# A change to a kernel

A Trainium2 kernel in Tile for eight cores. Each change is traced through the code before it is run; then its result is given, and at the end why.

## The inputs

From the reference program:

~~~python
kernel_name = 'mk_adj_resnorm_d4_adj_r2_5aefa1'
~~~

The reference program's inputs, by name, type and shape, before any split over the cores:

~~~text
x: bfloat16 [64, 128, 256]
adj: bfloat16 [64, 128, 128]
L0_gnn_W1: bfloat16 [512, 256]
L0_gnn_b1: bfloat16 [512]
L0_gnn_gamma: bfloat16 [512]
L0_gnn_beta: bfloat16 [512]
L0_gnn_W2: bfloat16 [256, 512]
L0_gnn_b2: bfloat16 [256]
L1_gnn_W_qk: bfloat16 [128, 256]
L1_gnn_W_v: bfloat16 [256, 256]
L2_gnn_Wv: bfloat16 [256, 256]
L2_gnn_bv: bfloat16 [256]
L2_gnn_aw: bfloat16 [512, 1]
L2_gnn_ab: bfloat16 [1]
L2_gnn_Wk: bfloat16 [3, 256, 256]
L2_gnn_bk: bfloat16 [3, 256]
L3_gnn_w: bfloat16 [256, 256]
L3_gnn_a: bfloat16 [256]
~~~

## The kernel

This version passes the check below.

~~~python
import concourse.bass as bass
import concourse.tile as tile
from concourse import mybir
from concourse.libnrt import (
    PhysicalAddress,
    get_dma_mask_from_physical,
    logical_to_physical_core_id,
)
from concourse.masks import make_identity
from concourse.replica_groups import CoreAddress
BF = mybir.dt.bfloat16
F16 = mybir.dt.float16
F32 = mybir.dt.float32
ALU = mybir.AluOpType
ACT = mybir.ActivationFunctionType
AX = mybir.AxisListType
EIGHT = ("core_a", "core_b", "hbm")
NG = 8
PAIRS = 4
D = 256
EPS = 1e-5
def input_shard_spec():
    return {"x": (EIGHT, None, None), "adj": (EIGHT, None, None)}
def _route_to_rank0(arm):
    node = arm.pa.node_id
    base = arm.logical - arm.logical % 8
    me = arm.pa.phys
    peer = logical_to_physical_core_id(base, node)
    addr = CoreAddress.from_physical(peer)
    return addr.pnc, addr.rid, get_dma_mask_from_physical(me, peer)
def kernel(tc, ins, outs):
    nc = tc.nc
    out = outs[0]
    V, S, G, T = nc.vector, nc.scalar, nc.gpsimd, nc.tensor
    import contextlib
    with contextlib.ExitStack() as st:
        cpool = st.enter_context(tc.sbuf_pool(name="const", bufs=1))
        gpool = st.enter_context(tc.sbuf_pool(name="graphs", bufs=1))
        wk = st.enter_context(tc.sbuf_pool(name="work", bufs=4))
        sm = st.enter_context(tc.sbuf_pool(name="small", bufs=8))
        ps = st.enter_context(tc.psum_pool(name="ps", bufs=8))
        def bank(shape, dt=F32):
            return ps.tile(shape, dt, tag="ps", name="ps")
        adj = gpool.tile([128, NG, 128], BF, name="adj")
        x = gpool.tile([128, NG, D], BF, name="x")
        adj_d = ins["adj"][:, :, :].rearrange("g c e -> c g e")
        x_d = ins["x"][:, :, :].rearrange("g c d -> c g d")
        w1 = cpool.tile([128, 4, 256], BF, name="w1")
        w2 = cpool.tile([128, 2, 512], BF, name="w2")
        gcol = cpool.tile([128, 4], BF, name="gcol")
        bcol = cpool.tile([128, 4], BF, name="bcol")
        b1c = cpool.tile([128, 4], BF, name="b1c")
        b2bc = cpool.tile([128, 256], BF, name="b2bc")
        wqk = cpool.tile([128, 256], BF, name="wqk")
        wv1 = cpool.tile([128, 2, 256], BF, name="wv1")
        wv2 = cpool.tile([128, 2, 256], BF, name="wv2")
        bvc = cpool.tile([128, 2], BF, name="bvc")
        awc = cpool.tile([128, 4], BF, name="awc")
        ab = cpool.tile([128, 1], BF, name="ab")
        wkk = cpool.tile([128, 3, 2, 256], BF, name="wkk")
        bk = cpool.tile([128, 256], BF, name="bk")
        w3 = cpool.tile([128, 2, 256], BF, name="w3")
        a3c = cpool.tile([128, 2], BF, name="a3c")
        def col(name, n):
            ap = ins[name][:] if len(ins[name].shape) == 1 else ins[name][:, :].rearrange("a b -> (a b)")
            return ap.rearrange("(k p) -> p k", p=128)
        def row(name, n):
            return ins[name][:].rearrange("(o n) -> o n", o=1).broadcast_to((128, n))
        for q in range(PAIRS):
            (nc.sync, nc.scalar)[q % 2].dma_start(out=adj[:, 2 * q:2 * q + 2, :], in_=adj_d[:, 2 * q:2 * q + 2, :])
            if q == 1:
                nc.sync.dma_start(out=x[:, 0:2, :], in_=x_d[:, 0:2, :])
                nc.scalar.dma_start(out=w1[:], in_=ins["L0_gnn_W1"][:, :].rearrange("(k p) d -> p k d", p=128))
        nc.sync.dma_start(out=w2[:], in_=ins["L0_gnn_W2"][:, :].rearrange("(k p) h -> p k h", p=128))
        nc.sync.dma_start(out=b1c[:], in_=col("L0_gnn_b1", 512))
        nc.sync.dma_start(out=gcol[:], in_=col("L0_gnn_gamma", 512))
        nc.sync.dma_start(out=bcol[:], in_=col("L0_gnn_beta", 512))
        nc.sync.dma_start(out=b2bc[:], in_=row("L0_gnn_b2", 256))
        nc.sync.dma_start(out=x[:, 2:4, :], in_=x_d[:, 2:4, :])
        nc.sync.dma_start(out=wqk[:], in_=ins["L1_gnn_W_qk"][:, :])
        nc.sync.dma_start(out=wv1[:], in_=ins["L1_gnn_W_v"][:, :].rearrange("(k p) d -> p k d", p=128))
        nc.sync.dma_start(out=x[:, 4:8, :], in_=x_d[:, 4:8, :])
        nc.sync.dma_start(out=wv2[:], in_=ins["L2_gnn_Wv"][:, :].rearrange("(k p) d -> p k d", p=128))
        nc.sync.dma_start(out=awc[:], in_=col("L2_gnn_aw", 512))
        nc.sync.dma_start(out=bvc[:], in_=col("L2_gnn_bv", 256))
        nc.sync.dma_start(out=ab[:], in_=row("L2_gnn_ab", 1))
        nc.sync.dma_start(out=w3[:], in_=ins["L3_gnn_w"][:, :].rearrange("(k p) o -> p k o", p=128))
        nc.sync.dma_start(out=a3c[:], in_=col("L3_gnn_a", 256))
        nc.sync.dma_start(out=wkk[:], in_=ins["L2_gnn_Wk"][:, :, :].rearrange("l (k p) o -> p l k o", p=128))
        V.memset(bk[:], 0.0)
        nc.sync.dma_start(out=bk[0:3, :], in_=ins["L2_gnn_bk"][:, :])
        psp = nc.sync.partition_id()
        idb = cpool.tile([128, 128], BF, name="idb")
        idh = cpool.tile([128, 128], F16, name="idh")
        idf = cpool.tile([128, 128], F32, name="idf")
        id2 = cpool.tile([128, 128], F16, name="id2")
        ones = cpool.tile([128, 128], BF, name="ones")
        onesf = cpool.tile([128, 128], F32, name="onesf")
        mhalf = cpool.tile([128, 8], F32, name="mhalf")
        make_identity(nc, idf[:])
        V.tensor_copy(idb[:], idf[:])
        V.tensor_copy(idh[:], idf[:])
        V.tensor_scalar(id2[:], idf[:], 2.0, None, op0=ALU.mult)
        V.memset(ones[:], 1.0)
        V.memset(onesf[:], 1.0)
        V.memset(mhalf[:], -0.5)
        def flat(t):
            return t.rearrange("p a b -> p (a b)")
        def scopy(o, i):
            S.copy(o, i)
        def spread(c):
            return c.broadcast_to((128, 128))
        vcopy = V.tensor_copy
        adjT = gpool.tile([128, NG, 128], BF, name="adjT")
        hT = gpool.tile([128, NG, 128], BF, name="hT")
        hN = gpool.tile([128, NG, 128], BF, name="hN")
        pT = gpool.tile([128, NG, 128], BF, name="pT")
        ra = gpool.tile([128, NG], F32, name="ra")
        def adjacency(q):
            gs = slice(2 * q, 2 * q + 2)
            pa = bank([128, 2, 128], BF)
            for i in range(2):
                T.transpose(pa[:, i, :], adj[:, 2 * q + i, :], idb[:])
            V.tensor_scalar(hN[:, gs, :], adj[:, gs, :], 0.0, None, op0=ALU.not_equal)
            V.tensor_scalar(hT[:, gs, :], pa[:], 0.0, None, op0=ALU.not_equal)
            scopy(adjT[:, gs, :], pa[:])
            yield
            pd = bank([128, 512])
            pdv = pd[:, 256:262].rearrange("p (a b) -> p a b", a=3)
            for i in range(2):
                g = 2 * q + i
                T.matmul(pd[:, 256 + i:257 + i], lhsT=hN[:, g, :], rhs=ones[:, 0:1], start=True, stop=True)
                T.matmul(pd[:, 258 + i:259 + i], lhsT=hT[:, g, :], rhs=adjT[:, g, 0:1], start=True, stop=True)
                T.matmul(pd[:, 260 + i:261 + i], lhsT=adjT[:, g, :], rhs=ones[:, 0:1], start=True, stop=True)
            yield
            gt = sm.tile([128, 2, 2], F32, name="gt")
            sf = sm.tile([128, 2, 2], F32, name="sf")
            bd = sm.tile([128, 2, 2], F32, name="bd")
            V.tensor_scalar(sf[:], pdv[:, 0:2, :], 1e-37, None, op0=ALU.max)
            V.tensor_scalar(gt[:], pdv[:, 0:2, :], 0.0, None, op0=ALU.is_gt)
            V.reciprocal(sf[:], sf[:])
            V.tensor_tensor(bd[:], sf[:], gt[:], op=ALU.mult)
            scopy(ra[:, gs], pdv[:, 2, :])
            yield
            for i in range(2):
                T.matmul(pd[:, 128 * i:128 * i + 128], lhsT=spread(bd[:, 1, i:i + 1]), rhs=idf[:], start=True, stop=True)
            hb = wk.tile([128, 2, 128], BF, name="hb", bufs=2)
            for i in range(2):
                V.scalar_tensor_tensor(hb[:, i, :], hT[:, 2 * q + i, :], bd[:, 0, i:i + 1], pd[:, 128 * i:128 * i + 128],
                                       op0=ALU.mult, op1=ALU.mult)
            yield
            for i in range(2):
                T.matmul(pd[:, 256 + 128 * i:384 + 128 * i], lhsT=hT[:, 2 * q + i, :], rhs=hb[:, i, :], start=True, stop=True)
            scopy(flat(pT[:, gs, :]), pd[:, 256:512])
            yield
        def transpose_into(dst, blocks, ident, dt, copy):
            p = bank([128, len(blocks), 128], dt)
            for i, b in enumerate(blocks):
                T.transpose(p[:, i, :], b, ident[:])
            copy(dst, flat(p[:]))
        w1T = cpool.tile([128, 2, 512], BF, name="w1T")
        w2T = cpool.tile([128, 4, 257], F16, name="w2T")
        w2r = cpool.tile([128, 4, 256], BF, name="w2r")
        w2g = cpool.tile([128, 4, 256], F16, name="w2g")
        wb = cpool.tile([128, 256], F16, name="wb")
        b1f = cpool.tile([128, 4], F32, name="b1f")
        wqkv = cpool.tile([128, 2, 384], BF, name="wqkv")
        ub = cpool.tile([128, 3, 2, 128], F16, name="ub")
        cb = cpool.tile([128, 2], F32, name="cb")
        w3c = cpool.tile([128, 2, 256], F16, name="w3c")
        xb = gpool.tile([128, NG, D], F16, name="xb")
        def weights1():
            vcopy(b1f[:], b1c[:])
            G.tensor_scalar(b2h[:], b2bc[:], 0.5, 0.0, op0=ALU.mult, op1=ALU.add)
            for k in range(2):
                transpose_into(w1T[:, k, :], [w1[:, h, k * 128:(k + 1) * 128] for h in range(4)], idb, BF,
                               (scopy, vcopy)[k])
            yield
        def weights2():
            G.tensor_copy(bvb[:], bcol[:].unsqueeze(2).to_broadcast((128, 4, 128)))
            for j in range(2):
                transpose_into(flat(w2r[:, 2 * j:2 * j + 2, :]),
                               [w2[:, k, h * 128:(h + 1) * 128] for h in (2 * j, 2 * j + 1) for k in range(2)],
                               idb, BF, scopy)
            gf = cpool.tile([128, 4], F32, name="gf")
            vcopy(gf[:], gcol[:])
            yield
            pm = bank([128, 2, 256])
            for h in range(4):
                V.tensor_scalar(w2g[:, h, :], w2r[:, h, :], gf[:, h:h + 1], None, op0=ALU.mult)
                T.matmul(pm[:, 0, :], lhsT=onh[:], rhs=w2g[:, h, :], start=h == 0, stop=h == 3)
            for h in range(4):
                T.matmul(pm[:, 1, :], lhsT=bvb[:, h, :], rhs=w2r[:, h, :], start=h == 0, stop=h == 3)
            yield
            for h in range(4):
                V.tensor_tensor(w2T[:, h, 0:256], w2g[:, h, :], pm[:, 0, :], op=ALU.subtract)
            scopy(wb[:], pm[:, 1, :])
            yield
        onh = cpool.tile([128, 128], F16, name="onh")
        V.memset(onh[:], 1.0 / 512)
        V.memset(w2T[:, :, 256:257], 1.0)
        b2h = cpool.tile([128, 256], BF, name="b2h")
        bvb = cpool.tile([128, 4, 128], BF, name="bvb")
        def weights3():
            sv = sm.tile([128, 2], F32, name="sv")
            wvr = cpool.tile([128, 2, 256], F32, name="wvr")
            for k in range(2):
                p = bank([128, 3, 128], BF)
                for j, b in enumerate([wqk[:, k * 128:(k + 1) * 128]] + [wv1[:, o, k * 128:(k + 1) * 128] for o in range(2)]):
                    T.transpose(p[:, j, :], b, idb[:])
                scopy(wqkv[:, k, 0:128], p[:, 0, :])
                S.activation(wvr[:, k, :], flat(p[:, 1:3, :]), ACT.Copy, accum_out=sv[:, k:k + 1])
            yield
            V.tensor_scalar(sv[:], sv[:], 1.0 / 256, None, op0=ALU.mult)
            for k in range(2):
                V.tensor_scalar(wqkv[:, k, 128:384], wvr[:, k, :], sv[:, k:k + 1], None, op0=ALU.subtract)
            yield
        def weights4():
            vT = cpool.tile([128, 2, 2, 256], BF, name="vT")
            for j, m in enumerate((wv2, w3)):
                transpose_into(vT[:, j, :, :].rearrange("p a b -> p (a b)"),
                               [m[:, k, o * 128:(o + 1) * 128] for o in range(2) for k in range(2)], idb, BF, scopy)
            yield
            for j in range(3):
                pu = bank([128, 2, 128])
                for k in range(2):
                    for o in range(2):
                        v = (awc[:, o:o + 1], awc[:, 2 + o:3 + o], a3c[:, o:o + 1])[j]
                        T.matmul(pu[:, k, :], lhsT=vT[:, j // 2, o, k * 128:(k + 1) * 128],
                                 rhs=spread(v), start=o == 0, stop=o == 1)
                scopy(ub[:, j, :, :], pu[:])
            pc = bank([128, 1])
            n = 0
            for o in range(2):
                for j in range(2):
                    T.matmul(pc[:], lhsT=spread(bvc[:, o:o + 1]), rhs=awc[:, 2 * j + o:2 * j + o + 1],
                             start=n == 0, stop=n == 3)
                    n += 1
            V.tensor_tensor(cb[:, 0:1], pc[:], ab[:], op=ALU.add)
            V.tensor_scalar(cb[:, 1:2], cb[:, 0:1], 0.2, None, op0=ALU.mult)
            yield
            s3 = sm.tile([128, 2], F32, name="s3")
            V.reduce_sum(s3[:], w3[:], axis=AX.X)
            V.tensor_scalar(s3[:], s3[:], 1.0 / 256, None, op0=ALU.mult)
            for k in range(2):
                V.tensor_scalar(w3c[:, k, :], w3[:, k, :], s3[:, k:k + 1], None, op0=ALU.subtract)
            yield
        fin = gpool.tile([128, NG, D], BF, name="fin")
        def power(v):
            r = sm.tile([128, 2], F32, name="rstd")
            G.tensor_tensor(r[:], v, mhalf[:, 0:2], op=ALU.pow)
            return r
        def mean_square(z):
            sq = wk.tile([128, 2, 256], BF, name="sq", bufs=2)
            ss = sm.tile([128, 2], F32, name="ss")
            for i in range(2):
                S.activation(sq[:, i, :], z[:, i, :], ACT.Square, scale=0.0625, accum_out=ss[:, i:i + 1])
            return ss
        def transposed(src, name):
            p = bank([128, 2, 2, 128], F16)
            for k in range(2):
                for i in range(2):
                    T.transpose(p[:, k, i, :], src[:, i, k * 128:(k + 1) * 128], idh[:])
            t = wk.tile([128, 2, 2, 128], F16, name=name)
            scopy(t[:].rearrange("p a b c -> p (a b c)"), p[:].rearrange("p a b c -> p (a b c)"))
            return t
        def layers(pr_):
            g0 = 2 * pr_
            gs = slice(g0, g0 + 2)
            p = bank([128, 2, 2, 128])
            for k in range(2):
                for i in range(2):
                    T.matmul(p[:, k, i, :], lhsT=x[:, g0 + i, k * 128:(k + 1) * 128], rhs=pT[:, g0 + i, :],
                             start=True, stop=True)
            pxT = wk.tile([128, 2, 256], BF, name="pxT")
            scopy(flat(pxT[:]), p[:].rearrange("p a b c -> p (a b c)"))
            for i in range(2):
                G.tensor_tensor(xb[:, g0 + i, :], x[:, g0 + i, :], b2h[:], op=ALU.add)
            yield
            rT = wk.tile([128, 4, 256], F16, name="rT", bufs=2)
            rq = wk.tile([128, 4, 256], BF, name="rq", bufs=2)
            for hh in range(2):
                p = bank([128, 2, 256])
                for j in range(2):
                    h = 2 * hh + j
                    for k in range(2):
                        T.matmul(p[:, j, :], lhsT=w1T[:, k, h * 128:(h + 1) * 128], rhs=pxT[:, k, :],
                                 start=k == 0, stop=k == 1)
                S.activation(rT[:, 2 * hh, :], p[:, 0, :], ACT.Relu, bias=b1f[:, 2 * hh:2 * hh + 1])
                V.tensor_scalar(rT[:, 2 * hh + 1, :], p[:, 1, :], b1f[:, 2 * hh + 1:2 * hh + 2], 0.0, op0=ALU.add, op1=ALU.max)
                V.tensor_tensor(rq[:, 2 * hh:2 * hh + 2, :], rT[:, 2 * hh:2 * hh + 2, :], rT[:, 2 * hh:2 * hh + 2, :], op=ALU.mult)
                yield
            rw = [bank([128, 512]) for i in range(2)]
            st_ = sm.tile([128, 2, 2], F32, name="st")
            for i in range(2):
                for h in range(4):
                    T.matmul(rw[i][:, 0:257], lhsT=rT[:, h, i * 128:(i + 1) * 128], rhs=w2T[:, h, :], start=h == 0, stop=h == 3)
                for h in range(4):
                    T.matmul(rw[i][:, 257:258], lhsT=rq[:, h, i * 128:(i + 1) * 128], rhs=ones[:, 0:1], start=h == 0, stop=h == 3)
                V.tensor_scalar(st_[:, :, i], rw[i][:, 256:258], 1.0 / 512, None, op0=ALU.mult)
            yield
            vr = sm.tile([128, 2], F32, name="vr")
            V.scalar_tensor_tensor(vr[:], st_[:, 0, :], -1.0, st_[:, 0, :], op0=ALU.mult, op1=ALU.mult)
            V.scalar_tensor_tensor(vr[:], st_[:, 1, :], EPS, vr[:], op0=ALU.add, op1=ALU.add)
            rs = power(vr[:])
            yield
            t = wk.tile([128, 2, 256], F16, name="t")
            for i in range(2):
                V.scalar_tensor_tensor(t[:, i, :], rw[i][:, 0:256], rs[:, i:i + 1], wb[:], op0=ALU.mult, op1=ALU.add)
            yield
            zp = bank([128, 2, 256])
            for i in range(2):
                T.matmul(zp[:, i, :], lhsT=id2[:], rhs=xb[:, g0 + i, :], start=True, stop=False)
                T.matmul(zp[:, i, :], lhsT=pT[:, g0 + i, :], rhs=t[:, i, :], start=False, stop=True)
            z = wk.tile([128, 2, 256], F16, name="z")
            scopy(z[:], zp[:])
            yield
            bs = sm.tile([128, 2, 6], F32, name="bs")
            mv = sm.tile([128, 2, 2], F32, name="mv")
            for i in range(2):
                V.bn_stats(bs[:, i, :], z[:, i, :])
            for i in range(2):
                V.bn_aggr(mv[:, i, :], bs[:, i, :])
            vr = sm.tile([128, 2], F32, name="vr")
            V.tensor_scalar(vr[:], mv[:, :, 1], EPS, None, op0=ALU.add)
            r = power(vr[:])
            yield
            x1 = wk.tile([128, 2, 256], F16, name="x1")
            for i in range(2):
                V.tensor_scalar(x1[:, i, :], z[:, i, :], mv[:, i, 0:1], r[:, i:i + 1], op0=ALU.subtract, op1=ALU.mult)
            yield
            xT = transposed(x1, "x1T")
            yield
            qk = wk.tile([128, 2, 128], F16, name="qk")
            b = bank([128, 512])
            for i in range(2):
                for k in range(2):
                    T.matmul(b[:, i * 128:(i + 1) * 128], lhsT=xT[:, k, i, :], rhs=wqkv[:, k, 0:128],
                             start=k == 0, stop=k == 1)
            scopy(flat(qk[:]), b[:, 0:256])
            yield
            for i in range(2):
                T.matmul(b[:, 256 + 64 * i:320 + 64 * i], lhsT=adjT[:, g0 + i, :], rhs=qk[:, i, 64:128],
                         start=True, stop=True)
            qa = wk.tile([128, 2, 64], F32, name="qa", bufs=2)
            ww = sm.tile([128, 2], F32, name="ww")
            for i in range(2):
                V.scalar_tensor_tensor(qa[:, i, :], b[:, 256 + 64 * i:320 + 64 * i], 1.0, qk[:, i, 0:64],
                                       op0=ALU.mult, op1=ALU.mult, accum_out=ww[:, i:i + 1])
            yield
            for i in range(2):
                T.matmul(b[:, 128 * i:128 * i + 128], lhsT=spread(ww[:, i:i + 1]), rhs=idf[:], start=True, stop=True)
            vp = bank([128, 2, 256])
            for i in range(2):
                for k in range(2):
                    T.matmul(vp[:, i, :], lhsT=xT[:, k, i, :], rhs=wqkv[:, k, 128:384], start=k == 0, stop=k == 1)
            mx = sm.tile([128, 2], F32, name="mx")
            V.reduce_max(mx[:], b[:, 0:256].rearrange("p (a b) -> p a b", a=2), axis=AX.X)
            wm = sm.tile([128, 2], F32, name="wm")
            V.tensor_tensor(wm[:], ww[:], mx[:], op=ALU.subtract)
            ee = sm.tile([128, 2], F32, name="ee")
            S.activation(ee[:], wm[:], ACT.Exp, scale=0.125)
            yield
            T.matmul(b[:, 384:386], lhsT=onesf[:], rhs=ee[:], start=True, stop=True)
            rr = sm.tile([128, 2], F32, name="rr")
            V.reciprocal(rr[:], b[:, 384:386])
            V.tensor_tensor(rr[:], ee[:], rr[:], op=ALU.mult)
            yield
            z = wk.tile([128, 2, 256], F16, name="z")
            for i in range(2):
                V.scalar_tensor_tensor(z[:, i, :], vp[:, i, :], rr[:, i:i + 1], x1[:, i, :],
                                       op0=ALU.mult, op1=ALU.add)
            ss = mean_square(z)
            yield
            vr = sm.tile([128, 2], F32, name="vr")
            V.tensor_scalar(vr[:], ss[:], EPS, None, op0=ALU.add)
            r = power(vr[:])
            yield
            x2 = wk.tile([128, 2, 256], F16, name="x2")
            for i in range(2):
                V.tensor_scalar(x2[:, i, :], z[:, i, :], r[:, i:i + 1], None, op0=ALU.mult)
            yield
            xT = transposed(x2, "x2T")
            yield
            b = bank([128, 512])
            for k in range(2):
                T.matmul(b[:, 0:256], lhsT=ub[:, 1, k, :], rhs=flat(xT[:, k, :, :]), start=k == 0, stop=False)
            for i in range(2):
                for k in range(2):
                    T.matmul(b[:, 128 * i:128 * i + 128], lhsT=xT[:, k, i, :], rhs=ub[:, 0, k, :], start=False, stop=i + k == 2)
            e1 = wk.tile([128, 2, 128], BF, name="e1")
            e2 = wk.tile([128, 2, 128], BF, name="e2")
            S.activation(flat(e1[:]), b[:, 0:256], ACT.Exp, bias=cb[:, 0:1])
            S.activation(flat(e2[:]), b[:, 0:256], ACT.Exp, bias=cb[:, 1:2], scale=0.2)
            y2 = wk.tile([128, 2, 256], F16, name="y2")
            yp = bank([128, 2, 256])
            for i in range(2):
                for k in range(2):
                    T.matmul(yp[:, i, :], lhsT=xT[:, k, i, :], rhs=wkk[:, 2, k, :], start=k == 0, stop=k == 1)
            yield
            V.tensor_tensor(e1[:], e1[:], e2[:], op=ALU.max)
            al = wk.tile([128, 2, 128], BF, name="al")
            V.tensor_tensor(al[:], e1[:], adjT[:, gs, :], op=ALU.mult)
            scopy(y2[:], yp[:])
            yield
            for i in range(2):
                T.matmul(b[:, i:1 + i], lhsT=al[:, i, :], rhs=ones[:, 0:1], start=True, stop=True)
            ri = sm.tile([128, 2], F32, name="ri")
            rib = sm.tile([128, 2], BF, name="rib")
            V.tensor_scalar(ri[:], b[:, 0:2], 1e-12, None, op0=ALU.add)
            with nc.allow_low_precision(reason="row scale of a bf16 matrix"):
                V.reciprocal(rib[:], ri[:])
            yield
            for i in range(2):
                T.matmul(b[:, 256 + 128 * i:384 + 128 * i], lhsT=spread(rib[:, i:i + 1]), rhs=idb[:], start=True, stop=True)
            tr = wk.tile([128, 2, 128], BF, name="tr")
            V.tensor_tensor(tr[:], b[:, 256:512].rearrange("p (a b) -> p a b", a=2), al[:], op=ALU.mult)
            yield
            y1 = wk.tile([128, 2, 256], F16, name="y1")
            yp = bank([128, 2, 256])
            for i in range(2):
                for k in range(2):
                    T.matmul(yp[:, i, :], lhsT=xT[:, k, i, :], rhs=wkk[:, 1, k, :], start=k == 0, stop=False)
                T.matmul(yp[:, i, :], lhsT=tr[:, i, :], rhs=y2[:, i, :], start=False, stop=True)
            scopy(y1[:], yp[:])
            yield
            yp = bank([128, 2, 256])
            for i in range(2):
                T.matmul(yp[:, i, :], lhsT=ones[:], rhs=bk[:], start=True, stop=False)
                for k in range(2):
                    T.matmul(yp[:, i, :], lhsT=xT[:, k, i, :], rhs=wkk[:, 0, k, :], start=False, stop=False)
                T.matmul(yp[:, i, :], lhsT=tr[:, i, :], rhs=y1[:, i, :], start=False, stop=True)
            z = wk.tile([128, 2, 256], F16, name="z")
            zs = sm.tile([128, 2], F32, name="zs")
            for i in range(2):
                V.scalar_tensor_tensor(z[:, i, :], yp[:, i, :], 0.0, x2[:, i, :], op0=ALU.max, op1=ALU.add,
                                       accum_out=zs[:, i:i + 1])
            ss = mean_square(z)
            yield
            vr = sm.tile([128, 2], F32, name="vr")
            zm = sm.tile([128, 2], F32, name="zm")
            V.tensor_scalar(zm[:], zs[:], 1.0 / 256, None, op0=ALU.mult)
            V.scalar_tensor_tensor(vr[:], zm[:], -1.0, zm[:], op0=ALU.mult, op1=ALU.mult)
            V.scalar_tensor_tensor(vr[:], vr[:], EPS, ss[:], op0=ALU.add, op1=ALU.add)
            r = power(vr[:])
            yield
            x3 = wk.tile([128, 2, 256], F16, name="x3")
            for i in range(2):
                V.tensor_scalar(x3[:, i, :], z[:, i, :], zm[:, i:i + 1], r[:, i:i + 1], op0=ALU.subtract, op1=ALU.mult)
            yield
            xT = transposed(x3, "x3T")
            yield
            b = bank([128, 512])
            for k in range(2):
                T.matmul(b[:, 0:256], lhsT=ub[:, 2, k, :], rhs=flat(xT[:, k, :, :]), start=k == 0, stop=False)
            for i in range(2):
                for k in range(2):
                    T.matmul(b[:, 128 * i:128 * i + 128], lhsT=xT[:, k, i, :], rhs=ub[:, 2, k, :], start=False, stop=i + k == 2)
            th = wk.tile([128, 2, 128], F32, name="th")
            S.activation(flat(th[:]), b[:, 0:256], ACT.Tanh, scale=0.125)
            e1 = wk.tile([128, 2, 128], BF, name="e1")
            e2 = wk.tile([128, 2, 128], BF, name="e2")
            S.activation(e1[:], th[:], ACT.Exp, scale=8.0)
            S.activation(e2[:], th[:], ACT.Exp, scale=0.8)
            xw = wk.tile([128, 2, 256], F16, name="xw")
            yp = bank([128, 2, 256])
            for i in range(2):
                for k in range(2):
                    T.matmul(yp[:, i, :], lhsT=xT[:, k, i, :], rhs=w3c[:, k, :], start=k == 0, stop=k == 1)
            yield
            V.tensor_tensor(e1[:], e1[:], e2[:], op=ALU.max)
            al = wk.tile([128, 2, 128], BF, name="al")
            V.tensor_tensor(al[:], e1[:], adjT[:, gs, :], op=ALU.mult)
            scopy(xw[:], yp[:])
            yield
            z = wk.tile([128, 2, 256], F16, name="z")
            up = bank([128, 2, 256])
            for i in range(2):
                T.matmul(b[:, i:i + 1], lhsT=al[:, i, :], rhs=ones[:, 0:1], start=True, stop=True)
            for i in range(2):
                T.matmul(up[:, i, :], lhsT=al[:, i, :], rhs=xw[:, i, :], start=True, stop=True)
            rt = sm.tile([128, 2], F32, name="rt")
            V.reciprocal(rt[:], b[:, 0:2])
            V.tensor_tensor(rt[:], rt[:], ra[:, gs], op=ALU.mult)
            yield
            for i in range(2):
                V.scalar_tensor_tensor(z[:, i, :], up[:, i, :], rt[:, i:i + 1], x3[:, i, :], op0=ALU.mult, op1=ALU.add)
            ss = mean_square(z)
            yield
            vr = sm.tile([128, 2], F32, name="vr")
            V.tensor_scalar(vr[:], ss[:], EPS, None, op0=ALU.add)
            r = power(vr[:])
            yield
            for i in range(2):
                V.tensor_scalar(fin[:, g0 + i, :], z[:, i, :], r[:, i:i + 1], None, op0=ALU.mult)
            yield
            send(pr_)
            yield
            yield
            yield
            store(pr_)
        gat = gpool.tile([128, 8, NG, D], BF, name="gat")
        out_v = out[:, :, :].rearrange("(r g) c d -> c r g d", r=8)
        cc = st.enter_context(tc.collective(replica_groups=[list(range(8))], sems=PAIRS, shared_outs=[gat[:]]))
        started = []
        def send(p):
            gs = slice(2 * p, 2 * p + 2)
            for arm in tc.SwitchCoreId([mybir.EngineType.Pool], n=128):
                if arm.logical % 8 == 0:
                    if not started:
                        cc.wait_entry_barrier(synchronizes=[])
                    inc = 0
                    for rk in range(1, 8):
                        peer = logical_to_physical_core_id(arm.logical + rk, arm.pa.node_id)
                        inc += bin(get_dma_mask_from_physical(peer, arm.pa.phys)).count("1")
                    cc.wait_inc(cc.sems[p], inc, acquire=[gat[:, :, gs, :]])
                else:
                    pnc, rid, mask = _route_to_rank0(arm)
                    cc.remote_dma(gat[:, arm.logical % 8, gs, :], fin[:, gs, :], remote_sem=cc.sems[p],
                                  pid=pnc, routing_id=rid, dma_engine_mask=mask)
            started.append(p)
        def store(p):
            gs = slice(2 * p, 2 * p + 2)
            with tc.If(psp == 0):
                nc.sync.dma_start(out=out_v[:, 0, gs, :], in_=fin[:, gs, :])
                for g in range(2 * p, 2 * p + 2):
                    nc.sync.dma_start(out=out_v[:, 1:8, g, :], in_=gat[:, 1:8, g, :])
        SKEW = 6
        plan = [(0.0, 0, weights1()), (0.5, 1, weights2()), (5.0, 3, weights3()), (9.0, 6, weights4())]
        for pr_ in range(PAIRS):
            plan.append((-5.0 + 2.0 * pr_, 10 + pr_, adjacency(pr_)))
            plan.append((1.0 + SKEW * pr_, 20 + pr_, layers(pr_)))
        while plan:
            t, n, gen = min(plan, key=lambda e: e[:2])
            plan.remove((t, n, gen))
            try:
                next(gen)
                plan.append((t + 1, n, gen))
            except StopIteration:
                pass
~~~

## The check

Each version is built for the chip and then run in the instruction-level simulator with its race detector on. The run must end, and the outputs must be finite and agree with the reference within bounds. A version can fail by a data race, a semaphore race, a deadlock, NaN or inf, wrong values, a read of memory that it has not written, or a refusal by the build. The simulator fills memory that was never written with NaN and refuses most reads of bytes that still belong to an earlier tile. Tile gives a tile its slot at its first write; tiles of one tag take their slots in the order in which the code first writes them, while other ready work may be reordered; a deadlock over slots is found when the kernel is built.

## Change 1, to the kernel above

~~~diff
--- before.py
+++ after.py
@@ -97,10 +97,10 @@
         ones = cpool.tile([128, 128], BF, name="ones")
         onesf = cpool.tile([128, 128], F32, name="onesf")
         mhalf = cpool.tile([128, 8], F32, name="mhalf")
-        make_identity(nc, idf[:])
-        V.tensor_copy(idb[:], idf[:])
-        V.tensor_copy(idh[:], idf[:])
-        V.tensor_scalar(id2[:], idf[:], 2.0, None, op0=ALU.mult)
+        make_identity(nc, idb[:])
+        V.tensor_copy(idf[:], idb[:])
+        V.tensor_copy(idh[:], idb[:])
+        V.tensor_scalar(id2[:], idb[:], 2.0, None, op0=ALU.mult)
         V.memset(ones[:], 1.0)
         V.memset(onesf[:], 1.0)
         V.memset(mhalf[:], -0.5)
@@ -525,7 +525,7 @@
                 nc.sync.dma_start(out=out_v[:, 0, gs, :], in_=fin[:, gs, :])
                 for g in range(2 * p, 2 * p + 2):
                     nc.sync.dma_start(out=out_v[:, 1:8, g, :], in_=gat[:, 1:8, g, :])
-        SKEW = 6
+        SKEW = 3
         plan = [(0.0, 0, weights1()), (0.5, 1, weights2()), (5.0, 3, weights3()), (9.0, 6, weights4())]
         for pr_ in range(PAIRS):
             plan.append((-5.0 + 2.0 * pr_, 10 + pr_, adjacency(pr_)))
~~~

### Trace

1. The diff has two hunks.
   - Hunk 1: `make_identity` now fills `idb` (bf16, [128,128]) instead of `idf`. `idf` (fp32), `idh` (fp16) and `id2` (fp16, times 2) are then derived from `idb`. All are bufs=1 const tiles, with no PSUM or semaphore.
   - Hunk 2: `SKEW` goes from 6 to 3, so `layers(p)` starts at 1, 4, 7, 10 instead of 1, 7, 13, 19. This touches program order, slots of the `ps`, `wk` and `sm` tags, and the places of `send` and `store`.

2. Is every identity written before it is read? `make_identity(nc, idb[:])` comes first, then the copies to `idf`, `idh` and `id2`. The earliest reader is `T.transpose(pa[:, i, :], adj[...], idb[:])`, which runs from the loop at the bottom of the kernel. All four are written under their own names, and Tile orders the reads.

3. Do values or dtypes change? An identity holds 0 and 1, exact in bf16, and 2.0 is exact in fp16. The Trainium skill (VectorE) says computation is fp32 internally, so the widening copy is exact. `idf` stays an fp32 tile, so `spread(bd...)` against `idf` keeps its operand dtypes. The body of `make_identity` is not printed; its target is still an SBUF tile of the same shape. Hunk 1 closes on the exactness of 0, 1 and 2.

4. Does any `layers` piece now precede its producer? `adjacency(p)` has pieces at -5+2p to -1+2p, and `pT` is written in the last: -1, 1, 3, 5. Readers start at 1, 4, 7, 10. `ra` and `adjT` come earlier still. `weights1` runs at 0 and `weights2` at 0.5, 1.5, 2.5; `w2T` and `wb` are first read by pair 0 in pieces 3 and 5, t=4 and t=6. `weights3` ends its writes at 6, before `wqkv` at piece 10, t=11. `weights4` writes at 9, 10, 11, before `ub` and `cb` at piece 18, t=19. Pair 0 keeps its times and later pairs follow it, so no read moves ahead of its writer.

5. Can eight `ps` banks run out? Banks held past a piece, by local piece k:
   - `rw` k=3–5 (2)
   - `b` 10–13 and `vp` 12–14
   - `b` 18–21 and `yp` 18–19
   - `b` 27–29, `yp` 27–28, `up` 29–30

   Every other bank dies in its piece. A pair needs at most 2 at any moment, so four pairs need at most 8, even if all peaked together.

6. Do the setup generators push step 5 over eight? At t=4, pair 0 is at k=3 (2 banks), pair 1 at k=0 (1), and `adjacency(3)` holds one `pd`: 4. At t=10 the pairs are at k=9, 6, 3, 0 needing 1, 1, 2, 1, and `weights4` uses one bank at a time, at most two if its successive tiles overlap: 7. In a late trip at t=28 the pairs are at 27, 24, 21, 18: 2+0+1+2 = 5. Program order itself is a feasible slot schedule, so no slot cycle arises on PSUM.

7. Do work tags with few slots overlap now? `rT` and `rq` have bufs=2 and live k=1–3; the next pair's k=1 is the earlier pair's k=4, so one is live. `qa` and `sq` live within one piece. `pxT`, `x1`, `x2`, `x3`, `t`, `qk`, `y1`, `y2`, `tr`, `th`, `xw` and the transposes have one tile per pair against bufs=4, so they never wait.

8. What of tags used several times per pair? `z` lives k=6–8, 14–16, 23–25, 30–32. At pair 0's k=16, pair 0 holds its second `z` and pair 3 (k=7) its first: 2 of 4. At k=31, pair 0 holds its fourth and pair 2 (k=25) its third: 2. `e1` and `e2` live 18–19 and 27–28; `al` lives 19–21 and 28–29; at k=28 pair 0 and pair 3 (k=19) hold one each, under 4. In `sm`, `rstd` spans two pieces, `vr` one, `ss` two, with at most a few live against 8. All closed by counting.

9. Could send and store order change, making rank 0 wait wrongly? `send` is k=33 and `store` k=36: sends at 34, 37, 40, 43 and stores at 37, 40, 43, 46. At the tie t=37 the key `e[:2]` puts n=20 first, so `store(0)` precedes `send(1)`, the same alternation as with 6. Each pair has its own `cc.sems[p]`, and `acquire=[gat[:, :, gs, :]]` covers just that slice. `started` still gates one entry barrier.

10. Can rank 0's Pool, blocked in `cc.wait_inc`, starve anything? Later pairs' `power` calls queue behind it on rank 0, but the peers' sends of pair p need only their own `fin`. After the entry barrier no peer waits on rank 0's later compute, so there is no cycle.

11. The forecast is a pass. The riskiest effect is the closer overlap on the shared `ps` tag, closed by the at-most-two-banks-per-pair count under `bufs=8`. A small doubt remains over the unprinted `make_identity` with a bf16 target.

Verdict before the run: it passes the check (chance of passing: 92 in 100).

### Result

The version passed the check.

## Why change 1 passed

A near version read memory that it had not written, or went out of bounds:

~~~text
concourse.bass_interp.WorkerFailure: Worker process crashed during simulation: 1 (exit code 1), 2 (exit code 1), 3 (exit code 1), 4 (exit code 1), 5 (exit code 1), 6 (exit code 1), 8 (exit code 1)
Worker 1 raised RuntimeError: Attempt to read data for sbuf tensor pT_173 (id: 34) accessed memory that's uninitialized
(The other workers' errors are in this exception's `raised`, and on stderr.)
~~~

From that version to this one:

~~~diff
--- before.py
+++ after.py
@@ -526,5 +526,5 @@
                 for g in range(2 * p, 2 * p + 2):
                     nc.sync.dma_start(out=out_v[:, 1:8, g, :], in_=gat[:, 1:8, g, :])
-        SKEW = 0
+        SKEW = 3
         plan = [(0.0, 0, weights1()), (0.5, 1, weights2()), (5.0, 3, weights3()), (9.0, 6, weights4())]
         for pr_ in range(PAIRS):
~~~

The easiest thing to break is the trace order of `pT`. `layers` reads `rhs=pT[:, g0 + i, :]` in its first piece, and the only writer is `scopy(flat(pT[:, gs, :]), pd[:, 256:512])` in the fifth piece of `adjacency` for the same pair. The plan starts `adjacency` at -5+2p, so the writes are traced at -1, 1, 3, 5. `plan.append((1.0 + SKEW * pr_, 20 + pr_, layers(pr_)))` with `SKEW = 3` starts the readers at 1, 4, 7, 10, always later.

With `SKEW = 0` all four readers start at 1. Pair 1 survives the tie because key 11 sorts before 21. Pairs 2 and 3 read at 1 what is written only at 3 and 5. The message, an uninitialized read of `pT_173`, fits; the pair is likely pair 2, traced first, though the message does not name it.

The deciding rule comes from the code and the message: program order fixes which write a read depends on, so a read traced before its writer has nothing to wait for.

The closer spacing also fits the slots: no pair needs more than two `ps` banks at once, and `bufs=8` serves four pairs. The identity hunk is exact, since 0, 1 and 2 are representable in all the dtypes used.

On a chip. No chip run of this version is shown, and a pass in the simulator leaves that open.

The trace in hindsight. Step 4 decided it: its times for writing and reading `pT` (-1, 1, 3, 5 against 1, 4, 7, 10) recount correctly. The bank counts in steps 5 and 6 hold as well: 4 at t=4, 7 at t=10, 5 at t=28.

Step 10 is false in "rank 0's Pool, blocked in `cc.wait_inc`" and in "later pairs' `power` calls queue behind it". The call passes no `block_collective=True`, so it only declares the coming count and holds no engine; later accesses to the acquired `gat` slice wait. The absence of a cycle stands all the more.

Step 3 left open the unprinted body of `make_identity` on a bf16 tile; the pass settles that for the build and simulator.

To carry over. When a change alters the start offsets of interleaved generators, compute for every pair when each shared tile's write and first read are traced, ties by key included, and check the slots held at the new overlap.
